# A change to a kernel

A Trainium2 kernel in raw Bass. Each change is traced through the code before it is run; then its result is given, and at the end why.

## The inputs

The reference program's inputs, by name, type and shape:

~~~text
L0_attn_a_x: float32 [8, 256, 128]
L0_attn_a_Wq: float32 [128, 1024]
L0_attn_a_Wk: float32 [128, 1024]
L0_attn_a_Wv: float32 [128, 1024]
L0_attn_a_Wo: float32 [1024, 128]
L0_attn_a_bo: float32 [128]
L0_attn_b_W_in: float32 [772, 128]
L0_attn_b_conv_w: float32 [512, 4]
L0_attn_b_conv_b: float32 [512]
L0_attn_b_dt_bias: float32 [4]
L0_attn_b_A_log: float32 [4]
L0_attn_b_D: float32 [4]
L0_attn_b_norm_w: float32 [256]
L0_attn_b_W_out: float32 [128, 256]
L0_ffn_shared_w1: float32 [512, 128]
L0_ffn_shared_w2: float32 [128, 512]
L0_ffn_experts_w1: float32 [8, 512, 128]
L0_ffn_experts_w2: float32 [8, 128, 512]
L0_ffn_gate_w: float32 [8, 128]
~~~

## The kernel

This version passes the check below. Parts that the changes do not touch are left out, as marked.

~~~python
from contextlib import ExitStack
import numpy as np
import concourse.bass as bass
from concourse import mybir
from concourse.alu_op_type import AluOpType as ALU
F32 = mybir.dt.float32
BF16 = mybir.dt.bfloat16
I32 = mybir.dt.int32
U32 = mybir.dt.uint32
ACT = mybir.ActivationFunctionType
AX = mybir.AxisListType
P = 128
B, N, D = 8, 256, 128
T = B * N // P
TB = N // P
H, DH = 16, 64
PAIRS = H // 2
EPS = 1e-5
SCALE = DH ** -0.5
LARGE = 3.0e38
def phase_semaphore(nc, sems, name):
    sems.append(nc.alloc_semaphore(name))
    return sems[-1]
def end_phase(nc, sems):
# ... lines 25 to 54 stand in the diff
        def sem(name):
            return phase_semaphore(nc, sems, name)
        wq = sb("wq", [P, H * DH])
        wk = sb("wk", [P, H * DH])
        wv = sb("wv", [P, H * DH])
        wo = sb("wo", [P, PAIRS, D])
        bo = sb("bo", [P, D])
        ident = sb("ident", [P, P])
        rel_i = sb("rel_i", [P, QW], I32)
        rel = sb("rel", [P, QW])
        relm = sb("relm", [P, QW])
        bias = sb("bias", [P, H, QW])
        XB = sb("XB", [P, T, D])
        stats = sb("stats", [P, TB, 6])
        mv = sb("mv", [P, TB, 2])
        veps = sb("veps", [P, TB])
        half = sb("half", [P, TB])
        rstd = sb("rstd", [P, TB])
        xn = sb("xn", [P, TB, D])
        xT = sb("xT", [P, N])
        qT = sb("qT", [P, PAIRS, N])
        kT = sb("kT", [P, PAIRS, N])
        V = sb("V", [P, TB, H, DH + 1])
        S = sb("S", [P, 4, QW])
        low = sb("low", [P, 4, 2])
        E = sb("E", [P, 4, QW])
        ET = sb("ET", [P, 2, 2, QW])
        rden = sb("rden", [P, 2, 4])
        O = sb("O", [P, TB, H * DH])
        OT = sb("OT", [P, PAIRS, N])
# ... lines 85 to 97 stand in the diff
        bias_ok = sem("bias_ok")
        xb_ok = sem("xb_ok")
        mean_ok = sem("mean_ok")
        stat_ok = sem("stat_ok")
        var_ok = sem("var_ok")
        rstd_ok = sem("rstd_ok")
        xn_ok = sem("xn_ok")
        s_ok = sem("s_ok")
        low_ok = sem("low_ok")
        e_ok = sem("e_ok")
        et_ps = sem("et_ps")
        et_even = sem("et_even")
        et_odd = sem("et_odd")
# ... lines 111 to 140 stand in the diff
                sp.wait_ge(clear_ok, 1)
                for layer in range(LAYERS):
                    sp.dma_start(dram[f"slots{layer}"].rearrange("(t p) d -> p t d", p=P), clear[:, :, :])\
                      .then_inc(later_in, 16)
                sp.wait_ge(later_in, 16 * (len(w) + LAYERS))
            @block.gpsimd
            def _(pool):
                pool.dma_start(bo[:, :], dram["bo"].rearrange("(a d) -> a d", a=1).broadcast_to([P, D]))\
                    .then_inc(bo_in, 16)
                pool.memset(ident[:, :], 1.0).then_inc(consts, 1)
                pool.wait_ge(consts, 1)
# ... lines 152 to 154 left out
                pool.memset(V[:, :, :, DH:DH + 1], 1.0).then_inc(consts, 1)
                pool.iota(rel_i[:, 0:P], [[-1, P]], base=0, channel_multiplier=1).then_inc(consts, 1)
                pool.iota(rel_i[:, P:QW], [[-1, N]], base=P, channel_multiplier=1).then_inc(consts, 1)
                pool.wait_ge(consts, 6)
                pool.tensor_copy(rel[:, :], rel_i[:, :]).then_inc(consts, 1)
                pool.wait_ge(consts, 7)
                pool.affine_select(out=relm[:, 0:P], in_=rel[:, 0:P], compare_op=ALU.is_ge, fill=-1e33,
                                   base=0, pattern=[[-1, P]], channel_multiplier=1).then_inc(consts, 1)
                pool.affine_select(out=relm[:, P:QW], in_=rel[:, P:QW], compare_op=ALU.is_ge, fill=-1e33,
                                   base=P, pattern=[[-1, N]], channel_multiplier=1).then_inc(consts, 1)
                pool.wait_ge(consts, 9)
                root = np.float32((2.0 ** 8) ** (1.0 / H))
                slopes = (np.float32(1.0) / root ** np.arange(1, H + 1, dtype=np.float32)) / np.float32(SCALE)
# ... lines 168 to 179 stand in the diff
                pool.memset(clear[:, :, :], 0.0).then_inc(consts, 1)
# ... lines 181 to 194 stand in the diff
                        dve.bn_aggr(mv[:, t, :], stats[:, t, :]).then_inc(mean_ok, 1)
                    dve.wait_ge(mean_ok, b * 4 + 4)
# ... lines 197 to 219 stand in the diff
                            for h in (2 * p, 2 * p + 1):
                                dve.wait_ge(bias_ok, h + 1)
                                dve.wait_ge(s_ok, b * H + h + 1)
                                if h >= 4:
                                    dve.wait_ge(e_ok, b * H + h - 3)
                                dve.sem_inc(passed, 1)
                                sc = bank[2 * (p % 2) + h % 2]
                                for q, (c0, c1) in enumerate(((0, P), (P, QW))):
                                    last = dve.tensor_tensor_reduce(
                                        S[:, h % 4, c0:c1], sc[:, c0:c1], bias[:, h, c0:c1], -SCALE, LARGE,
                                        ALU.add, ALU.min, low[:, h % 4, q:q + 1])
                                last.then_inc(low_ok, 1)
                        elif step == "turn":
                            dve.wait_ge(et_ps, b * H + 2 * p + 2)
                            if p >= 2:
                                dve.wait_ge(o_ps, b * PAIRS + p - 1)
                            dve.tensor_copy(ET[:, p % 2, 1, :], turned[1][:, 0:QW]).then_inc(et_odd, 1)
                        elif step == "values":
                            dve.wait_ge(o_ps, b * PAIRS + p + 1)
                            ov = O_ps[:, 0:4 * (DH + 1)].rearrange("p (h t d) -> p t h d", h=2, t=TB)
                            dve.reciprocal(rden[:, p % 2, :].rearrange("p (t h) -> p t h", t=TB),
                                           ov[:, :, :, DH]).then_inc(rden_ok, 1)
                            dve.wait_ge(rden_ok, b * PAIRS + p + 1)
                            for t in range(TB):
                                last = dve.tensor_tensor(
                                    O[:, t, P * p:P * p + P].rearrange("p (h d) -> p h d", h=2),
                                    ov[:, t, :, 0:DH],
# ... lines 247 to 296 stand in the diff
                            for h in (2 * p, 2 * p + 1):
                                act.wait_ge(low_ok, b * H + h + 1)
                                if h >= 4:
                                    act.wait_ge(et_ps, b * H + h - 3)
                                for q, (c0, c1) in enumerate(((0, P), (P, QW))):
                                    last = act.activation(E[:, h % 4, c0:c1], S[:, h % 4, c0:c1], ACT.Exp,
                                                          bias=low[:, h % 4, q:q + 1], scale=-1.0)
                                last.then_inc(e_ok, 1)
                        elif step == "turn":
                            act.wait_ge(et_ps, b * H + 2 * p + 1)
                            if p >= 2:
                                act.wait_ge(o_ps, b * PAIRS + p - 1)
# ... lines 309 to 373 stand in the diff
                            pe.wait_ge(et_odd, b * PAIRS + p + 1)
                            for e in range(2):
                                h = 2 * p + e
                                for t in range(TB):
                                    c = (2 * e + t) * (DH + 1)
                                    for k in range(t + 1):
                                        last = pe.matmul(O_ps[:, c:c + DH + 1],
                                                         ET[:, p % 2, e, P * (t + k):P * (t + k) + P],
                                                         V[:, k, h, :], start=(k == 0), stop=(k == t))
# ... lines 383 to 405 stand in the diff
                                    last = pe.matmul(O_ps[:, D * t:D * t + D], OT[:, c, P * t:P * t + P],
# ... lines 407 to 421 stand in the diff
NSLOT = 2 * B * N // P + E_N - 1
LAYERS = 2
ROW = D + 2
RESULTS = 2 * T * P
def slot_steps(eng, step, end):
    for j in range(7):
        step(j, j)
    with eng.Fori(0, 7) as i:
        for u in range(7, 11):
            step(i * 4 + u, u)
    for j in range(35, end):
# ... lines 433 to 435 left out
def ffn_phase(nc, sems, dram, X, w, layer):
    GROUP = 4
    GROUPS = T // GROUP
    with ExitStack() as ctx:
        def sb(name, shape, dt=F32):
            return ctx.enter_context(nc.sbuf_tensor(f"f{layer}_{name}", shape, dt))
        def sem(name):
            return phase_semaphore(nc, sems, f"f{layer}_{name}")
        stats = sb("stats", [P, T, 6])
# ... lines 445 to 449 left out
        xT = sb("xT", [P, T * P])
# ... lines 451 to 479 left out
        after = sb("after", [1, NSLOT, E_N])
# ... lines 481 to 491 left out
        bank = [ctx.enter_context(nc.psum_tensor(f"f{layer}_bank{i}", [P, 512], F32)) for i in range(8)]
# ... lines 493 to 496 left out
        xn_ok = sem("xn_ok")
        copied = sem("copied")
        xT_ps = sem("xT_ps")
        xT_ok = sem("xT_ok")
# ... lines 501 to 521 left out
        y_ps = sem("y_ps")
# ... lines 523 to 527 left out
        slots, results = dram[f"slots{layer}"], dram[f"results{layer}"]
        J = NSLOT
        def add_results(eng, g, s, done):
            eng.wait_ge(so_ok, GROUPS)
            eng.wait_ge(back[g], 16)
            for k in range(2):
                eng.tensor_tensor(X[:, s, :], X[:, s, :], Y[:, s, k, :], ALU.add).then_inc(done, 1)
                eng.wait_ge(done, 2 * g + k + 1)
        with nc.Block() as block:
            @block.sync
            def _(sp):
                def load(j, n):
                    sp.dma_start(xg[:, n % 4, :], slots[bass.ds(j * P, P), :]).then_inc(xg_in[n % 4], 16)
                def step(j, n):
                    if n + 4 < J:
                        sp.wait_ge(tag_ok, j + 1)
                        load(j + 4, n)
                sp.wait_ge(sent, 16 * 2 * T)
                for j in range(4):
                    load(j, j)
                slot_steps(sp, step, J)
                for n in range(4):
                    sp.wait_ge(y_out[n], 16 * ((J + 3 - n) // 4))
                for g in range(GROUPS):
                    s = slice(GROUP * g, GROUP * g + GROUP)
                    sp.dma_start(Y[:, s, :, :], results[0:RESULTS, :].rearrange("(p t k) d -> p t k d", p=P, k=2)
                                 [:, s, :, :]).then_inc(back[g], 16)
            @block.gpsimd
            def _(pool):
# ... lines 557 to 561 left out
                def reciprocal_root(g):
                    pool.wait_ge(mean_ok, 2 * GROUP * (g + 1))
                    s = slice(GROUP * g, GROUP * g + GROUP)
                    pool.tensor_scalar(veps[:, s], mv[:, s, 1], EPS, None, ALU.add).then_inc(veps_ok, 1)
                    pool.wait_ge(veps_ok, g + 1)
                    pool.tensor_tensor(rstd[:, s], veps[:, s], half[:, s], ALU.pow).then_inc(rstd_ok, 1)
                for g in range(GROUPS):
                    reciprocal_root(g)
# ... lines 570 to 585 left out
                for t in range(T):
                    for k in range(2):
                        pool.indirect_dma_start(
                            slots, bass.IndirectOffsetOnAxis(ap=slot_i[:, k, t:t + 1].bitcast(U32), axis=0),
                            xn[:, k, t, :], None).then_inc(sent, 16)
                def step(j, n):
                    pool.wait_ge(y_ok, j + 1)
                    pool.sem_inc(passed, 1)
                    pool.indirect_dma_start(
                        results, bass.IndirectOffsetOnAxis(ap=to[:, n % 4:n % 4 + 1].bitcast(U32), axis=0),
                        yo[:, n % 4, :], None).then_inc(y_out[n % 4], 16)
                slot_steps(pool, step, J)
                for g in range(GROUPS):
                    add_results(pool, g, slice(GROUP * g, GROUP * g + 1), pool_x)
            @block.vector
            def _(dve):
# ... lines 602 to 609 left out
                def row_stats(g):
                    for t in range(GROUP * g, GROUP * g + GROUP):
                        dve.bn_stats(stats[:, t, :], X[:, t, :]).then_inc(mean_ok, 1)
                    dve.wait_ge(mean_ok, 2 * GROUP * g + GROUP)
                    for t in range(GROUP * g, GROUP * g + GROUP):
                        dve.bn_aggr(mv[:, t, :], stats[:, t, :]).then_inc(mean_ok, 1)
                def row_norm(g):
                    dve.wait_ge(rstd_ok, g + 1)
                    for t in range(GROUP * g, GROUP * g + GROUP):
                        last = dve.tensor_scalar(xn[:, 0, t, 0:D], X[:, t, :], mv[:, t, 0:1], rstd[:, t:t + 1],
                                                 ALU.subtract, ALU.mult)
                    last.then_inc(xn_ok, 1)
                row_stats(0)
                for g in range(1, GROUPS):
                    row_stats(g)
                    row_norm(g - 1)
                row_norm(GROUPS - 1)
# ... lines 627 to 630 left out
                for k, choice in enumerate((first, second)):
                    chain(dve.tensor_reduce(best[:, k, :], L[:, :, :], AX.X, ALU.max))
                    chain(dve.tensor_tensor(eq[:, :, :], L[:, :, :], over_experts(best[:, k, :]), ALU.is_equal))
                    chain(dve.tensor_tensor(rank[:, :, :], eq[:, :, :], pr, ALU.mult))
                    chain(dve.tensor_reduce(top[:, k, :], rank[:, :, :], AX.X, ALU.max))
# ... lines 636 to 674 left out
                def weights(j, n):
# ... lines 676 to 678 left out
                    dve.tensor_copy(up[:, n % 2, :], w["e1"][:, bass.ds(start, HID)]).then_inc(up_ok, 1)
# ... lines 680 to 699 left out
            def _(act):
                for g in range(GROUPS):
                    act.wait_ge(xT_ps, g + 1)
                    act.activation(xT[:, 512 * g:512 * g + 512], bank[g][:, :], ACT.Copy).then_inc(xT_ok, 1)
                    s = slice(GROUP * g, GROUP * g + GROUP)
                    act.activation(xn[:, 1, s, 0:D], xn[:, 0, s, 0:D], ACT.Copy).then_inc(copied, 1)
# ... lines 706 to 713 left out
                def step(j, n):
                    if n < J:
                        act.wait_ge(h_ps, j + 1)
                        if n >= 2:
                            act.wait_ge(y_ps, j - 1)
                        act.activation(hT[:, n % 2, :], bank[2 + n % 2][:, :], ACT.Silu).then_inc(h_ok, 1)
                    if n >= 1:
                        act.wait_ge(tag_ok, j)
                        act.wait_ge(y_ps, j)
# ... lines 723 to 726 left out
            def _(pe):
                def logits(g):
                    pe.wait_ge(xT_ok, g + 1)
# ... lines 730 to 751 left out
                for g in range(GROUPS):
                    pe.wait_ge(xn_ok, g + 1)
                    for t in range(GROUP):
                        last = pe.transpose(bank[g][:, P * t:P * t + P], xn[:, 0, GROUP * g + t, 0:D], ident[:, :])
                    last.then_inc(xT_ps, 1)
# ... lines 757 to 778 left out
                def step(j, n):
# ... lines 780 to 792 left out
                    if n >= 1:
# ... lines 794 to 801 left out
                        last.then_inc(y_ps, 1)
# ... lines 803 to 806 left out
NH = 4
HD = 64
CH = NH * HD
TAPS = 4
def mixer_phase(nc, sems, dram, X):
# ... lines 812 to 815 left out
    with ExitStack() as ctx:
        def sb(name, shape, dt=F32):
            return ctx.enter_context(nc.sbuf_tensor(f"m_{name}", shape, dt))
        def sem(name):
            return phase_semaphore(nc, sems, f"m_{name}")
        w_in = sb("w_in", [P, 3 * CH + NH])
# ... lines 822 to 828 left out
        stats = sb("stats", [P, T, 6])
# ... lines 830 to 834 left out
        xT = sb("xT", [P, T * P])
# ... lines 836 to 868 left out
        bank = [ctx.enter_context(nc.psum_tensor(f"m_bank{i}", [P, 512], F32)) for i in range(8)]
# ... lines 870 to 875 left out
        xn_ok = sem("xn_ok")
        xT_ps = sem("xT_ps")
        xT_ok = sem("xT_ok")
# ... lines 879 to 907 left out
        y_ps = sem("y_ps")
# ... lines 909 to 915 left out
        o_ps = sem("o_ps")
        x_ok = sem("x_ok")
        with nc.Block() as block:
            @block.sync
            def _(sp):
                for name, tile in (("w_in", w_in), ("conv_w", conv_w), ("conv_b", conv_b), ("norm_w", norm_w),
                                   ("w_out", w_out)):
                    sp.dma_start(tile[:], dram[name]).then_inc(w_ok, 16)
                for name, tile in (("dt_bias", dt_bias), ("a_log", a_log), ("d_skip", d_skip)):
                    sp.dma_start(tile[:, :], dram[name].broadcast_to([P, NH])).then_inc(p_in, 16)
                sp.wait_ge(rows_ok, 1)
                sp.dma_start(dram["cum_rows"], cum_rows[:, :]).then_inc(rows_out, 16)
                sp.wait_ge(rows_out, 16)
# ... lines 929 to 934 left out
            def _(pool):
# ... lines 936 to 950 left out
                def segments(g):
                    if not (isinstance(g, int) and g == 0):
                        pool.wait_ge(decay_ok, g * ROWS)
                        pool.wait_ge(y_ps, g)
# ... lines 955 to 971 left out
                def mean_square(g):
                    pool.wait_ge(msq_ok, g + 1)
                    pool.wait_ge(x_ok, g * GT + 1)
# ... lines 975 to 978 left out
                def turn(g, has_next):
# ... lines 980 to 987 left out
            def _(dve):
# ... lines 989 to 996 left out
                with dve.Fori(0, T) as t:
                    dve.bn_stats(stats[:, bass.ds(t, 1), :], X[:, bass.ds(t, 1), :]).then_inc(stat, 1)
                dve.wait_ge(stat, T)
                for t in range(T):
                    dve.bn_aggr(mv[:, t, :], stats[:, t, :]).then_inc(stat, 1)
                n = 2 * T
                dve.wait_ge(stat, n)
                dve.tensor_scalar(veps[:, :], mv[:, :, 1], EPS, None, ALU.add).then_inc(var_ok, 1)
                dve.wait_ge(rstd_ok, 1)
                with dve.Fori(0, T) as t:
                    dve.tensor_scalar(xn[:, bass.ds(t, 1), :], X[:, bass.ds(t, 1), :], mv[:, bass.ds(t, 1), 0],
                                      rstd[:, bass.ds(t, 1)], ALU.subtract, ALU.mult).then_inc(xn_ok, 1)
                for g in range(2):
                    dve.wait_ge(xT_ps, 2 * g + 2)
                    dve.tensor_copy(xT[:, 512 * (2 * g + 1):512 * (2 * g + 2)], bank[2 * g + 1][:, :])\
                       .then_inc(xT_ok, 1)
# ... lines 1013 to 1019 left out
                dve.tensor_scalar(onep[:, :, :], small[:, :, :], 1.0, None, ALU.add).then_inc(onep_ok, 1)
# ... lines 1021 to 1040 left out
                def convolve(g):
                    for c in range(4):
                        dve.wait_ge(tap_ok, (g * 4 + c) * 2 + 2)
                        for k in range(TAPS - 1):
                            a = acc[:, c, :].rearrange("p (r l) -> p r l", r=ROWS)
                            dve.scalar_tensor_tensor(out=a, in0=U[:, c, :, k:k + N], scalar=conv_w[:, c, k:k + 1],
                                                     in1=a, op0=ALU.mult, op1=ALU.add).then_inc(conv, 1)
# ... lines 1048 to 1052 left out
                dve.sem_inc(y1_ok, 1)
                dve.sem_inc(x_ok, 1)
                def turn(g, has_next):
# ... lines 1056 to 1081 left out
                    for q in range(ROWS):
                        dve.wait_ge(y_ps, g + 1)
# ... lines 1084 to 1091 left out
                    dve.tensor_scalar(msq[:, :], ssq[:, :], 1.0 / CH, EPS, ALU.mult, ALU.add).then_inc(msq_ok, 1)
                    dve.wait_ge(yr_ok, g + 1)
                    dve.wait_ge(o_ps, g + 1)
                    for t in range(GT):
                        Xt = X[:, bass.ds(g * GT + t, 1), :].rearrange("p a d -> p (a d)")
                        dve.scalar_tensor_tensor(out=Xt, in0=bank[6][:, D * t:D * t + D], scalar=yr[:, t:t + 1],
                                                 in1=Xt, op0=ALU.mult, op1=ALU.add).then_inc(x_ok, 1)
# ... lines 1099 to 1102 left out
            def _(act):
                for g in range(2):
                    act.wait_ge(xT_ps, 2 * g + 1)
                    act.activation(xT[:, 1024 * g:1024 * g + 512], bank[2 * g][:, :], ACT.Copy).then_inc(xT_ok, 1)
# ... lines 1107 to 1112 left out
                def taps(g):
                    for c in range(4):
                        act.wait_ge(xbc_ps, g * 4 + c + 1)
                        ps = bank[(0, 1, 2, 7)[c]][:, :]
                        act.activation(U[:, c, :, TAPS - 1:TAPS - 1 + N], ps.rearrange("p (r l) -> p r l", r=ROWS),
                                       ACT.Copy).then_inc(tap_ok, 1)
# ... lines 1119 to 1131 left out
                act.sem_inc(ssq_ok, 1)
                def turn(g, has_next):
# ... lines 1134 to 1136 left out
                    for q in range(ROWS):
                        act.wait_ge(x_ps, g * ROWS + q + 1)
                        act.wait_ge(xdt_ok, g * ROWS + q + 1)
                        act.activation(xs[:, q * TB:q * TB + TB, :], bank[q][:, :].rearrange("p (t c) -> p t c", t=TB),
                                       ACT.Copy).then_inc(xs_ok, 1)
# ... lines 1142 to 1145 left out
                    for t in range(GT):
                        act.wait_ge(yg_ok, g * ROWS + t // TB + 1)
# ... lines 1148 to 1157 left out
            def _(pe):
                pe.wait_ge(consts, 9)
                pe.wait_ge(xn_ok, T)
                for t in range(T):
                    last = pe.transpose(bank[t // 4][:, P * (t % 4):P * (t % 4) + P], xn[:, t, :], ident[:, :])
                    if t % 4 == 3:
                        last.then_inc(xT_ps, 1)
                pe.wait_ge(xT_ok, 4)
# ... lines 1166 to 1170 left out
                def project(g):
                    for c in range(4):
                        pe.matmul(bank[(0, 1, 2, 7)[c]][:, :], w_in[:, CH + P * c:CH + P * c + P],
                                  xT[:, bass.ds(g * ROWS * N, ROWS * N)], start=True, stop=True).then_inc(xbc_ps, 1)
# ... lines 1175 to 1188 left out
                def turn(g, has_next):
# ... lines 1190 to 1215 left out
                    last.then_inc(y_ps, 1)
# ... lines 1217 to 1222 left out
                    pe.wait_ge(x_ok, g * GT + 1)
# ... lines 1224 to 1227 left out
                    last.then_inc(o_ps, 1)
# ... lines 1229 to 1232 left out
def hybrid_kernel(nc, dram, out, phases="afmf"):
    dram = dict(dram)
    for layer in range(LAYERS):
        dram[f"slots{layer}"] = nc.dram_tensor(f"slots{layer}", [NSLOT * P, ROW], F32).ap()
        dram[f"results{layer}"] = nc.dram_tensor(f"results{layer}", [RESULTS + NSLOT * P, D], F32).ap()
    dram["cum_rows"] = nc.dram_tensor("cum_rows", [T * NH, P], F32).ap()
    with ExitStack() as ctx:
        X = ctx.enter_context(nc.sbuf_tensor("X", [P, T, D], F32))
# ... lines 1241 to 1244 left out
        for phase in phases:
            if phase == "a":
                attention_phase(nc, sems, dram, X, w)
            elif phase == "f":
                ffn_phase(nc, sems, dram, X, w, layer)
                layer += 1
            elif phase == "m":
                mixer_phase(nc, sems, dram, X)
            end_phase(nc, sems)
        with nc.Block() as block:
            @block.sync
            def _(sp):
                sp.dma_start(out.rearrange("(t p) d -> p t d", p=P), X[:, :, :]).then_inc(stored, 16)
                sp.wait_ge(stored, 16)
# ... lines 1259 to 1275 left out
def kernel(**inputs):
# ... lines 1277 to 1280 left out
    dram = {n[3:]: nc.dram_tensor(n, list(a.shape), F32, kind="ExternalInput").ap() for n, a in arrays.items()}
# ... lines 1282 to 1285 left out
~~~

## The check

Each version is built for the chip and then run in the instruction-level simulator with its race detector on. The run must end, and the outputs must be finite and agree with the reference within bounds. A version can fail by a data race, a semaphore race, a deadlock, NaN or inf, wrong values, a read of memory that it has not written, or a refusal by the build. The simulator fills memory that was never written with NaN and refuses most reads of bytes that still belong to an earlier tile.

## Change 1, to the kernel above

~~~diff
--- before.py
+++ after.py
@@ -25,30 +25,31 @@
     nc.clear_and_free_semaphores(sems)
     nc.all_engine_barrier()
     sems.clear()
-def attention_steps(has_next):
+def attention_steps(behind, jobs, ahead):
     s = []
     for p in range(PAIRS):
         s.append(("scores", p))
+        if jobs:
+            s.append(("q", p))
+        if p == 1 and behind:
+            s.append(("project", 0))
         if p >= 1:
             s.append(("turn", p - 1))
         s.append(("exps", p))
+        if jobs:
+            s.append(("k", p))
         if p >= 2:
             s.append(("values", p - 2))
         if p >= 3:
             s.append(("outT", p - 3))
-        if has_next and p == 3:
-            s.append(("stats", 0))
-        if has_next and p == 4:
-            s.append(("norm", 0))
-        if has_next and p == 5:
-            s.append(("xT", 0))
-    jobs = [("job", j) for j in range(20)] if has_next else []
-    s += jobs[0:3] + [("turn", 7), ("values", 6), ("outT", 5)]
-    s += jobs[3:8] + [("values", 7), ("outT", 6)] + jobs[8:16] + [("outT", 7)] + jobs[16:20]
-    return s + [("project", 0)]
+        if ahead and p in (3, 5):
+            s.append(("stats" if p == 3 else "norm", 0))
+    v = [[("v", i)] if jobs else [] for i in range(4)]
+    s += v[0] + [("turn", 7), ("values", 6)] + v[1] + [("outT", 5), ("values", 7)]
+    s += v[2] + [("outT", 6)] + v[3] + [("outT", 7)]
+    return s + ([("xT", 0)] if ahead else []) + ([("project", 1)] if not jobs else [])
 def attention_phase(nc, sems, dram, X, w):
     QW = 3 * P
-    JOBS = 20
     with ExitStack() as ctx:
         def sb(name, shape, dt=F32):
             return ctx.enter_context(nc.sbuf_tensor(name, shape, dt))
@@ -85,13 +86,15 @@
         bank = [ctx.enter_context(nc.psum_tensor(f"bank{i}", [P, 512], F32)) for i in range(8)]
         turned = [bank[4], bank[5]]
         O_ps, side = bank[6], bank[7]
-        job_bank = [bank[7], bank[0], bank[1]]
+        job = bank[3]
+        v_bank = [bank[1], bank[2], bank[3], bank[4]]
         clear = sb("clear", [P, NSLOT, ROW])
         clear_i = sb("clear_i", [P, NSLOT], I32)
         later_in = sem("later_in")
         clear_ok = sem("clear_ok")
         x_in = sem("x_in")
-        w_in = sem("w_in")
+        x_rest = sem("x_rest")
+        w_in = {name: sem(f"{name}_in") for name in ("wq", "wk", "wv")}
         wo_in = sem("wo_in")
         bo_in = sem("bo_in")
         consts = sem("consts")
@@ -111,30 +114,36 @@
         o_ps = sem("o_ps")
         rden_ok = sem("rden_ok")
         o_ok = sem("o_ok")
-        side_ps = sem("side_ps")
-        side_ok = sem("side_ok")
-        job_ps = sem("job_ps")
-        job_act = sem("job_act")
-        job_dve = sem("job_dve")
+        outT_ps = sem("outT_ps")
+        outT_ok = sem("outT_ok")
+        xT_ps = sem("xT_ps")
+        xT_ok = sem("xT_ok")
+        q_ps = sem("q_ps")
+        q_ok = sem("q_ok")
+        k_ps = sem("k_ps")
+        k_ok = sem("k_ok")
+        v_ps = sem("v_ps")
+        v_even = sem("v_even")
+        v_odd = sem("v_odd")
         y_ps = sem("y_ps")
         x_ok = sem("x_ok")
         passed = sem("passed")
-        STEPS = attention_steps(True)
-        LAST = attention_steps(False)
-        SIDES = PAIRS + 1
-        def side_index(step, p, steps):
-            return 3 if step == "xT" else p + (p > 2 and steps is STEPS)
-        TURN_BEFORE_JOB = {0: 4, 3: 5, 9: 6, 18: 7}
-        JOB_BEFORE_TURN = {5: 0, 6: 6, 7: 15}
+        def v_part(i):
+            return V[:, i // 2, 8 * (i % 2):8 * (i % 2) + 8, 0:DH]
+        def rows(run, eng):
+            run(0, attention_steps(False, True, True))
+            with eng.Fori(1, B - 2) as b:
+                run(b, attention_steps(True, True, True))
+            run(B - 2, attention_steps(True, True, False))
+            run(B - 1, attention_steps(True, False, False))
         with nc.Block() as block:
             @block.sync
             def _(sp):
-                for g in range(2):
-                    sp.dma_start(X[:, 8 * g:8 * g + 8, :],
-                                 dram["x"].rearrange("(t p) d -> p t d", p=P)[:, 8 * g:8 * g + 8, :])\
-                      .then_inc(x_in, 16)
-                    if g == 0:
-                        sp.wait_ge(x_in, 16)
+                x_tiles = dram["x"].rearrange("(t p) d -> p t d", p=P)
+                sp.dma_start(X[:, 0:2 * TB, :], x_tiles[:, 0:2 * TB, :]).then_inc(x_in, 16)
+                for name, tile in (("wq", wq), ("wk", wk), ("wv", wv)):
+                    sp.dma_start(tile[:, :], dram[name]).then_inc(w_in[name], 16)
+                sp.dma_start(X[:, 2 * TB:T, :], x_tiles[:, 2 * TB:T, :]).then_inc(x_rest, 16)
                 sp.dma_start(wo[:, :, :], dram["wo"].rearrange("(c p) d -> p c d", p=P)).then_inc(wo_in, 16)
                 for name in w:
                     sp.dma_start(w[name][:, :], dram[name]).then_inc(later_in, 16)
@@ -168,12 +177,14 @@
                 def reciprocal_root(b):
                     pool.wait_ge(var_ok, b + 1)
                     pool.tensor_tensor(rstd[:, :], veps[:, :], half[:, :], ALU.pow).then_inc(rstd_ok, 1)
-                reciprocal_root(0)
+                for b in range(2):
+                    reciprocal_root(b)
                 for h in range(H):
                     pool.tensor_scalar(bias[:, h, :], relm[:, :], float(slopes[h]), None, ALU.mult)\
                         .then_inc(bias_ok, 1)
                 pool.wait_ge(bo_in, 16)
-                pool.wait_ge(x_in, 32)
+                pool.wait_ge(x_in, 16)
+                pool.wait_ge(x_rest, 16)
                 pool.tensor_tensor(XB[:, :, :], X[:, :, :],
                                    bo[:, :].rearrange("p (a d) -> p a d", a=1).broadcast_to([P, T, D]),
                                    ALU.add).then_inc(xb_ok, 1)
@@ -181,14 +192,13 @@
                 pool.iota(clear_i[:, :], [[P, NSLOT]], base=RESULTS, channel_multiplier=1).then_inc(consts, 1)
                 pool.wait_ge(consts, 11)
                 pool.tensor_copy(clear[:, :, D], clear_i[:, :]).then_inc(clear_ok, 1)
-                with pool.Fori(1, B) as b:
+                with pool.Fori(2, B) as b:
                     reciprocal_root(b)
             @block.vector
             def _(dve):
                 def row_stats(b):
                     for t in range(TB):
                         dve.bn_stats(stats[:, t, :], X[:, bass.ds(b * TB + t, 1), :]).then_inc(mean_ok, 1)
-                    dve.wait_ge(x_in, 32)
                     dve.wait_ge(mean_ok, b * 4 + 2)
                     dve.sem_inc(passed, 1)
                     for t in range(TB):
@@ -197,23 +207,20 @@
                     dve.tensor_scalar(veps[:, :], mv[:, :, 1], EPS, None, ALU.add).then_inc(var_ok, 1)
                 def row_norm(b):
                     dve.wait_ge(rstd_ok, b + 1)
+                    if not (isinstance(b, int) and b == 0):
+                        dve.wait_ge(xT_ps, b)
                     for t in range(TB):
                         last = dve.tensor_scalar(xn[:, t, :], X[:, bass.ds(b * TB + t, 1), :],
                                                  mv[:, t, 0:1], rstd[:, t:t + 1], ALU.subtract, ALU.mult)
                     last.then_inc(xn_ok, 1)
-                def project_out(b, j):
-                    if j % 2 == 0:
-                        return
-                    dve.wait_ge(job_ps, b * JOBS + j + 1)
-                    copy_job(dve.tensor_copy, j).then_inc(job_dve, 1)
-                def copy_job(copy, j):
-                    ps = job_bank[j % 3]
-                    if j < 16:
-                        dst = qT if j % 4 in (0, 3) else kT
-                        return copy(dst[:, j // 2, :], ps[:, 0:N])
-                    t, half_v = (j - 16) // 2, (j - 16) % 2
-                    return copy(V[:, t, 8 * half_v:8 * half_v + 8, 0:DH],
-                                ps[:, :].rearrange("p (h d) -> p h d", d=DH))
+                def k_out(b, p):
+                    dve.wait_ge(k_ps, b * PAIRS + p + 1)
+                    dve.tensor_copy(kT[:, p, :], job[:, N:2 * N]).then_inc(k_ok, 1)
+                def v_out(b, i):
+                    if i % 2:
+                        dve.wait_ge(v_ps, b * 4 + i + 1)
+                        dve.tensor_copy(v_part(i), v_bank[i][:, :].rearrange("p (h d) -> p h d", d=DH))\
+                           .then_inc(v_odd, 1)
                 def run(b, steps):
                     for step, p in steps:
                         if step == "scores":
@@ -247,50 +254,46 @@
                                     rden[:, p % 2, 2 * t:2 * t + 2].rearrange("p (h a) -> p h a", a=1)
                                     .broadcast_to([P, 2, DH]), ALU.mult)
                             last.then_inc(o_ok, 1)
+                            if p == PAIRS - 1 and ("v", 0) in steps:
+                                v_out(b + 1, 1)
+                        elif step == "v" and p == 3:
+                            v_out(b + 1, p)
+                        elif step == "k":
+                            k_out(b + 1, p)
                         elif step == "stats":
-                            row_stats(b + 1)
+                            row_stats(b + 2)
                         elif step == "norm":
-                            row_norm(b + 1)
-                        elif step == "job":
-                            project_out(b + 1, p)
+                            row_norm(b + 2)
                         elif step == "project":
-                            dve.wait_ge(y_ps, b + 1)
+                            r = b - 1 + p
+                            dve.wait_ge(y_ps, r + 1)
                             dve.wait_ge(xb_ok, 1)
-                            dve.tensor_tensor(X[:, bass.ds(b * TB, TB), :],
+                            dve.tensor_tensor(X[:, bass.ds(r * TB, TB), :],
                                               O_ps[:, 0:TB * D].rearrange("p (t d) -> p t d", t=TB),
-                                              XB[:, bass.ds(b * TB, TB), :], ALU.add).then_inc(x_ok, 1)
-                dve.sem_inc(x_ok, 1)
+                                              XB[:, bass.ds(r * TB, TB), :], ALU.add).then_inc(x_ok, 1)
                 dve.wait_ge(x_in, 16)
-                row_stats(0)
-                row_norm(0)
-                for j in range(JOBS):
-                    project_out(0, j)
-                with dve.Fori(0, B - 1) as b:
-                    run(b, STEPS)
-                run(B - 1, LAST)
+                for b in range(2):
+                    row_stats(b)
+                    row_norm(b)
+                for p in range(PAIRS):
+                    k_out(0, p)
+                for i in range(4):
+                    v_out(0, i)
+                dve.wait_ge(x_rest, 16)
+                rows(run, dve)
             @block.scalar
             def _(act):
-                act.dma_start(wq[:, :], dram["wq"]).then_inc(w_in, 16)
-                act.wait_ge(w_in, 16)
-                act.dma_start(wk[:, :], dram["wk"]).then_inc(w_in, 16)
-                act.wait_ge(w_in, 32)
-                act.dma_start(wv[:, :], dram["wv"]).then_inc(w_in, 16)
-                def job_out(b, j):
-                    if j % 2:
-                        return
-                    act.wait_ge(job_ps, b * JOBS + j + 1)
-                    ps = job_bank[j % 3]
-                    if j < 16:
-                        dst = qT if j % 4 in (0, 3) else kT
-                        act.activation(dst[:, j // 2, :], ps[:, 0:N], ACT.Copy).then_inc(job_act, 1)
-                    else:
-                        t, half_v = (j - 16) // 2, (j - 16) % 2
-                        act.activation(V[:, t, 8 * half_v:8 * half_v + 8, 0:DH],
-                                       ps[:, :].rearrange("p (h d) -> p h d", d=DH), ACT.Copy)\
-                           .then_inc(job_act, 1)
-                def side_out(b, step, p, dst, steps):
-                    act.wait_ge(side_ps, b * SIDES + side_index(step, p, steps) + 2)
-                    act.activation(dst, side[:, 0:N], ACT.Copy).then_inc(side_ok, 1)
+                def q_out(b, p):
+                    act.wait_ge(q_ps, b * PAIRS + p + 1)
+                    act.activation(qT[:, p, :], job[:, 0:N], ACT.Copy).then_inc(q_ok, 1)
+                def v_out(b, i):
+                    if i % 2 == 0:
+                        act.wait_ge(v_ps, b * 4 + i + 1)
+                        act.activation(v_part(i), v_bank[i][:, :].rearrange("p (h d) -> p h d", d=DH), ACT.Copy)\
+                           .then_inc(v_even, 1)
+                def xT_out(b):
+                    act.wait_ge(xT_ps, b + 1)
+                    act.activation(xT[:, :], side[:, 0:N], ACT.Copy).then_inc(xT_ok, 1)
                 def run(b, steps):
                     for step, p in steps:
                         if step == "exps":
@@ -309,65 +312,86 @@
                             act.activation(ET[:, p % 2, 0, :], turned[0][:, 0:QW], ACT.Copy)\
                                .then_inc(et_even, 1)
                         elif step == "outT":
-                            side_out(b, step, p, OT[:, p, :], steps)
+                            act.wait_ge(outT_ps, b * PAIRS + p + 1)
+                            act.activation(OT[:, p, :], side[:, 0:N], ACT.Copy).then_inc(outT_ok, 1)
+                        elif step == "q":
+                            q_out(b + 1, p)
+                        elif step == "v" and p == 2:
+                            act.wait_ge(o_ps, b * PAIRS + PAIRS)
+                            v_out(b + 1, 0)
+                            v_out(b + 1, 2)
                         elif step == "xT":
-                            side_out(b, step, p, xT[:, :], steps)
-                        elif step == "job":
-                            job_out(b + 1, p)
-                act.wait_ge(side_ps, 1)
-                act.activation(xT[:, :], side[:, 0:N], ACT.Copy).then_inc(side_ok, 1)
-                for j in range(JOBS):
-                    job_out(0, j)
-                with act.Fori(0, B - 1) as b:
-                    run(b, STEPS)
-                run(B - 1, LAST)
+                            xT_out(b + 2)
+                xT_out(0)
+                for p in range(PAIRS):
+                    q_out(0, p)
+                for i in range(4):
+                    v_out(0, i)
+                xT_out(1)
+                rows(run, act)
             @block.tensor
             def _(pe):
-                def transposes_x():
+                def transposes_x(b):
+                    pe.wait_ge(xn_ok, b + 1)
                     for t in range(TB):
                         last = pe.transpose(side[:, P * t:P * t + P], xn[:, t, :], ident[:, :])
-                    last.then_inc(side_ps, 1)
-                def job_free(b, j):
-                    pe.wait_ge(job_dve if j % 2 else job_act, b * (JOBS // 2) + j // 2 + 1)
-                def job(b, j):
-                    if j >= 3:
-                        job_free(b, j - 3)
-                    ps = job_bank[j % 3]
-                    if j < 16:
-                        c = j // 2
-                        w = wq if j % 4 in (0, 3) else wk
-                        pe.matmul(ps[:, 0:N], w[:, P * c:P * c + P], xT[:, :], start=True, stop=True)\
-                          .then_inc(job_ps, 1)
-                    else:
-                        t, half_v = (j - 16) // 2, (j - 16) % 2
-                        pe.matmul(ps[:, :], xT[:, P * t:P * t + P], wv[:, 512 * half_v:512 * half_v + 512],
-                                  start=True, stop=True).then_inc(job_ps, 1)
+                    last.then_inc(xT_ps, 1)
+                def q_chunk(b, p):
+                    if not (isinstance(b, int) and b == 0 and p == 0):
+                        pe.wait_ge(q_ok, b * PAIRS + p)
+                    if p == 0 and not (isinstance(b, int) and b == 0):
+                        pe.wait_ge(v_even, b * 2)
+                    pe.matmul(job[:, 0:N], wq[:, P * p:P * p + P], xT[:, :], start=True, stop=True)\
+                      .then_inc(q_ps, 1)
+                def k_chunk(b, p):
+                    if not (isinstance(b, int) and b == 0 and p == 0):
+                        pe.wait_ge(k_ok, b * PAIRS + p)
+                    pe.matmul(job[:, N:2 * N], wk[:, P * p:P * p + P], xT[:, :], start=True, stop=True)\
+                      .then_inc(k_ps, 1)
+                def v_quarter(b, i):
+                    if i == 2:
+                        pe.wait_ge(q_ok, (b + 1) * PAIRS)
+                        pe.wait_ge(k_ok, (b + 1) * PAIRS)
+                    pe.matmul(v_bank[i][:, :], xT[:, P * (i // 2):P * (i // 2) + P],
+                              wv[:, 512 * (i % 2):512 * (i % 2) + 512], start=True, stop=True).then_inc(v_ps, 1)
                 def run(b, steps):
+                    behind = ("project", 0) in steps
+                    jobs = ("v", 0) in steps
+                    ahead = ("xT", 0) in steps
                     for step, p in steps:
                         if step == "scores":
                             if p == 0:
-                                for j in (17, 18, 19):
-                                    job_free(b, j)
-                            if p >= 2:
-                                pe.wait_ge(low_ok, b * H + 2 * p - 2)
+                                pe.wait_ge(q_ok, (b + 1) * PAIRS)
+                                pe.wait_ge(k_ok, (b + 1) * PAIRS)
                             for h in (2 * p, 2 * p + 1):
-                                rows = slice(DH * (h % 2), DH * (h % 2) + DH)
-                                sc = bank[2 * (p % 2) + h % 2]
-                                pe.matmul(sc[:, 0:P], qT[rows, p, 0:P], kT[rows, p, 0:P], start=True, stop=True)
-                                pe.matmul(sc[:, P:QW], qT[rows, p, P:N], kT[rows, p, :], start=True, stop=True)\
+                                if h >= 3:
+                                    pe.wait_ge(low_ok, b * H + h - 2)
+                                elif h == 1:
+                                    pe.wait_ge(v_even, b * 2 + 1)
+                                elif h == 2:
+                                    pe.wait_ge(v_odd, b * 2 + 1)
+                                r = slice(DH * (h % 2), DH * (h % 2) + DH)
+                                sc = bank[h % 3]
+                                pe.matmul(sc[:, 0:P], qT[r, p, 0:P], kT[r, p, 0:P], start=True, stop=True)
+                                pe.matmul(sc[:, P:QW], qT[r, p, P:N], kT[r, p, :], start=True, stop=True)\
                                   .then_inc(s_ok, 1)
                         elif step == "turn":
                             for h in (2 * p, 2 * p + 1):
                                 pe.wait_ge(e_ok, b * H + h + 1)
                                 if p >= 1:
                                     pe.wait_ge(et_odd if h % 2 else et_even, b * PAIRS + p)
+                                elif h == 0:
+                                    pe.wait_ge(v_odd, b * 2 + 2)
                                 for k in range(3):
                                     last = pe.transpose(turned[h % 2][:, P * k:P * k + P],
                                                         E[:, h % 4, P * k:P * k + P], ident[:, :])
                                 last.then_inc(et_ps, 1)
                         elif step == "values":
                             if p == 0:
-                                pe.wait_ge(x_ok, b + 1)
+                                if behind:
+                                    pe.wait_ge(x_ok, b)
+                                pe.wait_ge(v_even, b * 2 + 2)
+                                pe.wait_ge(v_odd, b * 2 + 2)
                             else:
                                 pe.wait_ge(o_ok, b * PAIRS + p)
                             pe.wait_ge(et_even, b * PAIRS + p + 1)
@@ -383,23 +407,34 @@
                             last.then_inc(o_ps, 1)
                         elif step == "outT":
                             pe.wait_ge(o_ok, b * PAIRS + p + 1)
-                            pe.wait_ge(side_ok, b * SIDES + side_index(step, p, steps) + 1)
-                            if p in JOB_BEFORE_TURN and steps is STEPS:
-                                job_free(b + 1, JOB_BEFORE_TURN[p])
+                            if p >= 1:
+                                pe.wait_ge(outT_ok, b * PAIRS + p)
+                            elif jobs:
+                                pe.wait_ge(xT_ok, b + 2)
+                            else:
+                                pe.wait_ge(outT_ok, b * PAIRS)
                             for t in range(TB):
                                 last = pe.transpose(side[:, P * t:P * t + P], O[:, t, P * p:P * p + P], ident[:, :])
-                            last.then_inc(side_ps, 1)
+                            last.then_inc(outT_ps, 1)
                         elif step == "xT":
-                            pe.wait_ge(xn_ok, b + 2)
-                            pe.wait_ge(side_ok, b * SIDES + side_index(step, p, steps) + 1)
-                            transposes_x()
-                        elif step == "job":
-                            if p in TURN_BEFORE_JOB:
-                                pe.wait_ge(side_ok, b * SIDES + side_index("outT", TURN_BEFORE_JOB[p], steps) + 2)
-                            job(b + 1, p)
+                            pe.wait_ge(outT_ok, b * PAIRS + PAIRS)
+                            transposes_x(b + 2)
+                        elif step == "q":
+                            if p == 0:
+                                pe.wait_ge(xT_ok, b + 2)
+                            q_chunk(b + 1, p)
+                        elif step == "k":
+                            k_chunk(b + 1, p)
+                        elif step == "v":
+                            if p == 0:
+                                pe.wait_ge(low_ok, b * H + H)
+                            if p == 3:
+                                pe.wait_ge(et_even, b * PAIRS + PAIRS)
+                            v_quarter(b + 1, p)
                         elif step == "project":
-                            pe.wait_ge(side_ok, b * SIDES + SIDES + (steps is STEPS))
-                            pe.wait_ge(o_ok, b * PAIRS + PAIRS)
+                            r = b - 1 + p
+                            pe.wait_ge(outT_ok, r * PAIRS + PAIRS)
+                            pe.wait_ge(o_ok, r * PAIRS + PAIRS)
                             pe.wait_ge(wo_in, 16)
                             for t in range(TB):
                                 for c in range(PAIRS):
@@ -407,15 +442,20 @@
                                                      wo[:, c, :], start=(c == 0), stop=(c == PAIRS - 1))
                             last.then_inc(y_ps, 1)
                 pe.wait_ge(consts, 9)
-                pe.wait_ge(xn_ok, 1)
-                transposes_x()
-                pe.wait_ge(side_ok, 1)
-                pe.wait_ge(w_in, 48)
-                for j in range(JOBS):
-                    job(0, j)
-                with pe.Fori(0, B - 1) as b:
-                    run(b, STEPS)
-                run(B - 1, LAST)
+                transposes_x(0)
+                pe.wait_ge(xT_ok, 1)
+                for p in range(PAIRS):
+                    if p == 0:
+                        pe.wait_ge(w_in["wq"], 16)
+                    q_chunk(0, p)
+                    if p == 0:
+                        pe.wait_ge(w_in["wk"], 16)
+                    k_chunk(0, p)
+                pe.wait_ge(w_in["wv"], 16)
+                for i in range(4):
+                    v_quarter(0, i)
+                transposes_x(1)
+                rows(run, pe)
 E_N = 8
 HID = 512
 HC = HID // P
~~~

### Trace

1. The diff, hunk by hunk.
- `attention_steps(behind, jobs, ahead)`: new order of steps, with "q", "k" and "v" replacing "job"; "project" is now 0 (previous row) or 1 (own row).
- Banks: `job = bank[3]`, `v_bank = [bank[1], bank[2], bank[3], bank[4]]`; `job_bank` is gone.
- Semaphores: `x_rest`, dict `w_in`, `outT_ps/ok`, `xT_ps/ok`, `q_*`, `k_*`, `v_ps`, `v_even`, `v_odd`; `side_*` and `job_*` are gone.
- `rows`: row 0, loop over rows 1..5, row 6, row 7.
- Sync: x in two parts, and the three weights.
- Pool: two roots before the bias, loop from 2.
- DVE: `row_norm` waits on `xT_ps`; `k_out`, `v_out`; "project" uses `r = b - 1 + p`.
- ACT: `q_out`, `v_out`, `xT_out`; the weight loads are removed.
- PE: `q_chunk`, `k_chunk`, `v_quarter`; scores go into `bank[h % 3]`; new waits on turn, values, outT and project.

2. Inputs. `x_in` covers tiles 0..3 and `x_rest` tiles 4..15. DVE waits `x_in` 16, and rows 0 and 1 read only tiles 0..3. `dve.wait_ge(x_rest, 16)` stands before `rows`, so `row_stats(2)` is covered. PE waits each of `w_in["wq"]`, `["wk"]` and `["wv"]` to 16 before first use, one DMA per semaphore. Pool waits for both x parts before XB. Every first read has its writer.

3. Prologue on DVE and Pool. `row_stats(0)` raises `mean_ok` to 4, Pool raises `rstd_ok` to 1, and `row_norm(0)` gives `xn_ok` 1. `row_stats(1)` waits `mean_ok` 6, then 8. `row_norm(1)` waits `rstd_ok` 2 and `xT_ps` 1, so xn is not overwritten before PE's transposes of row 0 complete. Pool runs both roots before the 16 bias operations. No cycle appears.

4. Prologue on PE and ACT, bank 3. PE issues `q_chunk(0,0)` into `job[:, 0:N]`, bytes 0..1023 of bank 3, with `q_ps` 1. Then `k_chunk(0,0)` has b = 0, p = 0, so it skips the `k_ok` wait and waits only for `w_in["wk"]`; it writes bytes 1024..2047 of the same bank. ACT's `q_out(0,0)` waits `q_ps` 1 and reads bytes 0..1023. Question: does a wait keep the k matmul off the bank while ACT reads it? None does: the k chunk never waits on `q_ok` of the same p. At p = 1, `q_chunk` waits `q_ok` 1 but not `k_ok`, so q(0,1) may be written while DVE copies k(0,0) from bytes 1024..2047. ACT reading q and DVE reading k can also meet. The Trainium skill's PSUM page says two engines on one bank and quadrant at once collide even at disjoint columns, reads against reads included. This is a bank conflict by timing, with disjoint bytes.

5. V banks in the prologue. Quarters 0 and 1 go to fresh banks 1 and 2. Quarter 2 goes to bank 3 after `q_ok` 8 and `k_ok` 8, so all job copies are done. Quarter 3 goes to fresh bank 4. ACT copies 0 and 2 (`v_even` 1, 2); DVE copies 1 and 3 (`v_odd` 1, 2). `transposes_x(1)` follows `xT_ok` 1, and ACT's second write of xT follows `xT_ps` 2, which is after all earlier PE reads of xT. Closed.

6. Scores, PE side, row 0. Writes are `bank[h % 3]`: h = 0 in bank 0, 1 in bank 1 (after `v_even` 1), 2 in bank 2 (after `v_odd` 1), 3 in bank 0 after `low_ok` 1, 4 in bank 1 after `low_ok` 2, 5 in bank 2 after 3, 6 in bank 0 after 4. This is a consistent ring of three, provided the reader uses the same ring.

7. Scores, DVE side. The DVE hunk from old line 197 ends at `if step == "scores":`, and the next one starts at old line 247. The reader between them is unchanged: `sc = bank[2 * (p % 2) + h % 2]`. Its banks are h = 0 in 0, 1 in 1, 2 in 2, 3 in 3, 4 in 0, 5 in 1, 6 in 2, 7 in 3. Question: do both formulas name the same bank? For h = 0, 1 and 2, yes. For h = 3, PE writes bank 0 and DVE reads bank 3. For h = 4 it is bank 1 against bank 0; for h = 5, bank 2 against bank 1.

8. What bank 3 holds at h = 3 of row 0. The order is scores 0, q 0, exps 0, k 0, scores 1, q 1. `q_chunk(1,0)` wrote columns 0:256 and `k_chunk(1,0)` columns 256:512 of bank 3. DVE waits `s_ok` 4 and then reads `bank[3]` columns 0:128 and 128:384, which are the next row's q and k. PE's next instruction is `q_chunk(1,1)` into columns 0:256, with its only wait `q_ok` 9, met by ACT's copy of q(1,0). Nothing there names `low_ok`. So a PE write and a DVE read of the same columns are unordered, on overlapping bytes rather than merely one bank.

9. The same on the ring banks. At h = 4 DVE reads bank 0 and then raises `low_ok` to 5. PE's h = 6 write to bank 0 waits only `low_ok` 4, which h = 3 satisfies. A second overlapping, unordered pair. Where timing happened to spare them, head 3's scores would still be q data instead of its logits, so finite wrong values would follow in `S`, `E` and the output.

10. Remaining places. `v_quarter(b+1,0)` into bank 1 waits `low_ok` b*16+16, so all score reads are past. Turn 0 waits `v_odd` b*2+2 before rewriting bank 4. "project" in rows 1..6 comes after scores 1; `values` 0 then waits `x_ok` b, which is r + 1 for r = b - 1. outT 0 waits `xT_ok` b+2 while jobs run, or the last `outT_ok` in row 7. `row_norm(b+2)` waits `xT_ps` b+2, raised by row b+1's transposes. In row 0 no counter needed before h = 3 lacks a producer: `q_ok` 8, `k_ok` 8, `v_even` 1 and `v_odd` 1 all come from the prologue. No stop is found ahead of the conflicts.

11. Weighing. The strongest fault is the writer's `bank[h % 3]` against the reader's `bank[2 * (p % 2) + h % 2]`: from head 3 of the first row DVE reads a bank that PE is free to overwrite. The bank 3 sharing between q and k copies is unordered even earlier, in the prologue. Wrong values would come only at the end of the run, after a race detector has seen these pairs. The forecast is a data race in PSUM.

Verdict before the run: it fails with a data race (chance of passing: 3 in 100).

### Result

The version failed with a data race.

~~~text
PsumBankConflict: PSUM bank conflict (core 0): Activation READ(bank3) and the earlier PE WRITE(bank3) both use PSUM bank 3, partitions 0-31, and nothing orders them: the earlier instruction is PE instruction #4 and engine Activation is only synchronized with PE instructions through #3.
Prior Instruction I-1590 :  PE Matmult wait:S[wk_in]>=16 out=[dt.float32@bank3_set+256:[[512, 128], [1, 256]]] in=[dt.float32@xT_set:[[256, 128], [1, 256]], dt.float32@wk_set:[[1024, 128], [1, 128]]] start_tensor_calc=True stop_tensor_calc=True tile_size=(128, 128) tile_position=(0, 0)  update:S[k_ps]++1
Current Instruction I-1013 : ACT Activation wait:S[q_ps]>=1 out=[dt.float32@qT_set:[[2048, 128], [1, 256]]] in=[dt.float32@bank3_set:[[512, 128], [1, 256]], 0, 1, 0] func=ActivationFunctionType.Copy  update:S[q_ok]++1
~~~

## Trying a fix

Step 4 found it: PE #4 is `k_chunk(0,0)`, waiting only `wk_in`, while ACT's `q_ps>=1` copy covers PE through #3. Bank 3 needs one user at a time, q copy before k write and k copy before next q write. Step 7's slip, DVE's `sc` against PE's `bank[h % 3]`, is mended too.

~~~diff
--- before.py
+++ after.py
@@ -231,5 +231,5 @@
                                     dve.wait_ge(e_ok, b * H + h - 3)
                                 dve.sem_inc(passed, 1)
-                                sc = bank[2 * (p % 2) + h % 2]
+                                sc = bank[h % 3]
                                 for q, (c0, c1) in enumerate(((0, P), (P, QW))):
                                     last = dve.tensor_tensor_reduce(
@@ -339,5 +339,5 @@
                 def q_chunk(b, p):
                     if not (isinstance(b, int) and b == 0 and p == 0):
-                        pe.wait_ge(q_ok, b * PAIRS + p)
+                        pe.wait_ge(k_ok, b * PAIRS + p)
                     if p == 0 and not (isinstance(b, int) and b == 0):
                         pe.wait_ge(v_even, b * 2)
@@ -345,6 +345,5 @@
                       .then_inc(q_ps, 1)
                 def k_chunk(b, p):
-                    if not (isinstance(b, int) and b == 0 and p == 0):
-                        pe.wait_ge(k_ok, b * PAIRS + p)
+                    pe.wait_ge(q_ok, b * PAIRS + p + 1)
                     pe.matmul(job[:, N:2 * N], wk[:, P * p:P * p + P], xT[:, :], start=True, stop=True)\
                       .then_inc(k_ps, 1)
~~~

Bank 3 now passes from q write to ACT copy to k write to DVE copy to the next q write, so `k_ok` covers the earlier q copy as well. DVE reads the bank that PE wrote, and the `low_ok` counts fit three banks. The new risk is a cycle of waits, but each copy awaited stands behind work already issued. A fault elsewhere in the large reordering may still be hidden; a pass is likely. Chance of passing: 85 in 100.

The patched version passed the check.

The pass confirms that the three hunks together suffice in the simulator; the patched version was not run on a chip. It cures the fault by keeping one user at a time in bank 3, and the shared bank needs that order. It gives up overlap between a q or k matmul and the other half's copy. In the prologue k could instead use bank 0, free until the first scores. No run tested the `sc` hunk alone.

## Why change 1 failed

The Trainium skill's PSUM page gives the rule: a TensorE write and a ScalarE read of one bank and quadrant collide even at disjoint columns. Before the change, successive jobs took separate banks in `job_bank`, and `job_free` guarded each reuse. A chip is exposed whenever the two accesses overlap: error status 1004 and wrong data read. Not run there.

The trace in hindsight. Step 4 decided it. Step 11 calls the writer's `bank[h % 3]` against the reader's formula the strongest fault; the fault that the run met first is the sharing of bank 3 in the prologue, which step 11 itself puts earlier.

Step 9, "head 3's scores would still be q data": of the columns 0:384 read, 256:384 are k data, as step 8 says.

The second fault, steps 7 to 9, is real in the code, but no message names it; the patched version removes it with `sc = bank[h % 3]`. The failing run stopped before reaching it, so its effect was never shown by a run.

To carry over. When two engines use the same quadrant of one PSUM bank, check that a wait orders every pair of their accesses, PE write against copy and copy against copy alike, since disjoint columns do not separate them. When a writer's bank formula changes, check that the reader's changes too.
